# A change to a kernel

A Trainium2 kernel in raw Bass. Each change is traced through the code before it is run; then its result is given, and at the end why.

## The inputs

From the reference program:

~~~python
kernel_name = 'mk_adaln_d1_jaxref_r4_555c22'
~~~

The reference program's inputs, by name, type and shape:

~~~text
L0_attn_x: float32 [4, 512, 512]
L0_attn_Wq: float32 [512, 2048]
L0_attn_bq: float32 [2048]
L0_attn_Wk: float32 [512, 2048]
L0_attn_bk: float32 [2048]
L0_attn_Wv: float32 [512, 2048]
L0_attn_bv: float32 [2048]
L0_attn_Wo: float32 [2048, 512]
L0_attn_bo: float32 [512]
L0_ffn_gate_weight: float32 [8, 512]
L0_ffn_w_gate: float32 [8, 352, 512]
L0_ffn_w_up: float32 [8, 352, 512]
L0_ffn_w_down: float32 [8, 512, 352]
L0_ffn_sw_gate: float32 [704, 512]
L0_ffn_sw_up: float32 [704, 512]
L0_ffn_sw_down: float32 [512, 704]
L0_c: float32 [4, 512]
L0_wmod: float32 [512, 3072]
~~~

## The kernel

This version passes the check below. Parts that the changes do not touch are left out, as marked.

~~~python
from contextlib import ExitStack
import numpy as np
import concourse.bass as bass
from concourse import mybir
F32 = mybir.dt.float32
F32R = mybir.dt.float32r
I32 = mybir.dt.int32
U32 = mybir.dt.uint32
ALU = mybir.AluOpType
ACT = mybir.ActivationFunctionType
AX_X = mybir.AxisListType.X
P = 128
D = 512
DC = D // P
B = 4
T = 512
TT = T // P
# ... lines 18 to 20 left out
HP = H // 2
HD = H * P
NIT = HP * B
TRI = TT * (TT + 1) // 2 * P
E = 8
# ... lines 26 to 30 left out
WE = 2 * DC * F + FC * D
# ... lines 32 to 61 left out
UNITS = [("q", 2), ("q", 3), ("k", 0), ("q", 4), ("k", 1), ("q", 5), ("k", 2), ("q", 6), ("k", 3), ("q", 7),
         ("k", 4), ("k", 5), ("k", 6), ("k", 7)]
NU = len(UNITS)
HALVES = [(i, s) for i in range(NU - 2) for s in range(2)] + [(NU - 2, 0), (NU - 1, 0), (NU - 2, 1), (NU - 1, 1)]
NV = len(HALVES)
K_NO = {v: k for k, v in enumerate([v for v, (i, _) in enumerate(HALVES) if UNITS[i][0] == "k"])}
NK = len(K_NO)
# ... lines 69 to 72 left out
SUMS = {2 * i - 3: i for i in range(2, NU)}
# ... lines 74 to 111 left out
def adaln_layer(nc, x, wq, bq, wk, bk, wv, bv, wo, bo, gate_t, wexp, c_t, wmod, ident_in, causal_in,
                tri_in, coef_in, out):
    ctx = ExitStack()
    with ctx:
        def sem(name):
            return ctx.enter_context(nc.semaphore(name))
# ... lines 118 to 129 left out
        bank = [ctx.enter_context(nc.psum_tensor(f"bank{i}", [P, T], F32)) for i in range(8)]
        ident = sbuf(ctx, "ident", [P, P])
# ... lines 132 to 136 left out
        bo_b = sbuf(ctx, "bo_b", [P, D])
        acc = sbuf(ctx, "acc", [P, NT, D])
# ... lines 139 to 145 left out
        rstd = sbuf(ctx, "rstd", [P, TT])
# ... lines 147 to 155 left out
        ct = [acc_cols[:, at:at + T] for at in (DC * D + 2 * T, DC * D + 3 * T)]
        e1_s, g_s, w_s, u_s = (acc_cols[:, 2 * DC * D + k * T:2 * DC * D + (k + 1) * T] for k in range(4))
# ... lines 158 to 181 left out
        ln_rs0 = sbuf(s1, "ln_rstd_seed", [P, B, TT])
        s1.close()
        ring = [k_ring[:, e] for e in range(3)]
# ... lines 185 to 198 left out
        wv_raw = sbuf(s2, "wv_raw", [P, DC, 2 * P])
        q_raw = sbuf(s2, "q_raw", [P, H, 64])
        wv_hi = sbuf(s2, "wv_hi", [P, DC, 2 * P], F32R)
        wv_lo = sbuf(s2, "wv_lo", [P, DC, 2 * P], F32R)
# ... lines 203 to 234 left out
        xin = sbuf(s3, "xin", [P, 2, D])
# ... lines 236 to 288 left out
        mod_full = sem("mod_full")
# ... lines 290 to 311 left out
        ul_ok = sem("unit_lo_ok")
# ... lines 313 to 315 left out
        w_full = sem("product_full")
# ... lines 317 to 319 left out
        kh_ok = sem("k_hi_parts")
        kl_ok = sem("k_lo_parts")
        k_st = [sem(f"k_st{e}") for e in range(3)]
        wv_ld = sem("wv_ld")
        wo_ld = sem("wo_ld")
        k_ld = [sem("k_ld_even"), sem("k_ld_odd")]
        wv_ok = sem("wv_ok")
        wv_hi_ok = sem("wv_hi_ok")
        wo_ok = sem("wo_ok")
        acc_ok = sem("acc_ok")
        q_ld = sem("q_ld")
        q_ok = sem("q_split")
        v_full = sem("v_full")
# ... lines 333 to 352 left out
        bo_ld = sem("bo_ld")
# ... lines 354 to 359 left out
        c_seed = sem("c_seed")
        c_xn = sem("c_xn")
# ... lines 362 to 364 left out
        h2_ok = sem("h2_ok")
        h2_st = sem("h2_st")
# ... lines 367 to 370 left out
        xin_ld = [sem("xin_ld0"), sem("xin_ld1")]
# ... lines 372 to 407 left out
        def wait_apart(eng, *waits):
            waits = [(s, v if isinstance(v, int) else eng.to_reg(v)) for s, v in waits]
            eng.wait_ge(c_ld, 16)
            for s, v in waits:
                eng.wait_ge(s, v)
# ... lines 413 to 416 left out
        def walk_steps(eng, step):
            step(0, 0, True, False)
            with eng.Fori(0, HP - 1) as p:
# ... lines 420 to 431 left out
        rows_t = rows_d.rearrange("(t p) d -> p t d", p=P)
        y_t = y_d.rearrange("(t p) d -> p t d", p=P)
        q_v = q_d.rearrange("b j p t -> p b j t")
        k_v = k_d.rearrange("n p k h t -> p n (k h t)")
        def stage1_over(eng):
# ... lines 437 to 443 stand in the diff
                    (half_ok, sum_count(v, (None, G_SUM, W_SUM, C22, C11, C12, C21)[k])))
        @block.sync
        def _(sp):
# ... lines 447 to 457 left out
            sp.dma_start(ident[:, :], ident_in).then_inc(const_ld, 16)
# ... lines 459 to 464 left out
            sp.wait_ge(mod_full, 1)
# ... lines 466 to 480 left out
            def load_h(k):
                for which, part in enumerate((h_hi, h_lo)):
                    sp.dma_start(part[:, (2 * k + 1) * DC:(2 * k + 1) * DC + 2, :].bitcast(F32), h_d[k, which])                      .then_inc(h_ld, 16)
            def plain(b):
# ... lines 485 to 489 left out
                if b == 1:
                    store_mod(3)
                    sp.wait_ge(mod_full, 3)
                    mod_weights(2, w_x)
            def half(v):
                i, s = HALVES[v]
                kind, pair = UNITS[i]
                if v in RAW:
                    sp.wait_ge(ul_ok, 2 * (RAW[v] - 2) + 1)
                    sp.wait_ge(sum_ok, 4 * (RAW[v] - 1))
                    raw_weights(RAW[v])
                if v - 2 in MOD_AFTER:
                    m = MOD_AFTER[v - 2]
                    store_mod(m)
                    if m < 5:
                        sp.wait_ge(mod_full, MOD_ORDER.index(m) + 1)
                        mod_weights(MOD_ORDER[MOD_ORDER.index(m) + 1], w_x)
                b0, b1 = 2 * s, 2 * s + 1
                if kind == "q":
                    for ready, b, h, slot in (((half_ok, sum_count(v, C22)), b1, 1, 3),
                                              ((half_ok, sum_count(v, C11)), b0, 0, 0),
                                              ((half_ok, sum_count(v, C12)), b1, 0, 1),
                                              ((half_ok, sum_count(v, C21)), b0, 1, 2)):
                        sp.wait_ge(*ready)
                        store_q(b, pair * 2 + h, slot)
                else:
                    kv = K_NO[v]
                    for k, (done, count, b, h) in enumerate(((k22_ok, kv + 1, b1, 1), (kl_ok, 3 * kv + 1, b0, 0),
                                                             (kl_ok, 3 * kv + 2, b1, 0), (kl_ok, 3 * kv + 3, b0, 1))):
                        e = (4 * kv + k) % 3
                        sp.wait_ge(done, count)
                        sp.dma_start(k_d[pair * B + b, :, :, h, :], ring[e].bitcast(F32)).then_inc(k_st[e], 16)
                if v == 3:
                    sp.dma_start(bo_b[:, :], bo.to_broadcast([P, D])).then_inc(bo_ld, 16)
# ... lines 524 to 538 stand in the diff
                sp.dma_start(q_raw[:, :, :], q_v[:, b, :, bass.ds(p * 64, 64)]).then_inc(q_ld, 16)
            def load_k(n, s):
                sp.dma_start(k_both[s][:, :, :, :].bitcast(F32).rearrange("p k h t -> p (k h t)").unsqueeze(1),
# ... lines 542 to 549 stand in the diff
            sp.dma_start(wo_raw[:, :, :], wo_v[:, 0:2, :]).then_inc(wo_ld, 16)
            for s in range(2):
                sp.dma_start(ch_raw[:, s, :], wexp[:, s * CH:(s + 1) * CH]).then_inc(ch_ld[s], 16)
            def load_mods(b):
                sp.wait_ge(v_full, (NIT - B + b) * 2 + 2)
                sp.dma_start(mods[:, b, :, :].rearrange("p k d -> p (k d)"),
                             mod_d[b:b + 1, 2 * D:6 * D].to_broadcast([P, 4 * D])).then_inc(mods_ld[b], 16)
            def load_xr(b):
                if b:
                    sp.wait_ge(x1_ok, b)
                sp.dma_start(xr[:, :, :], x_t[:, b * TT:(b + 1) * TT, :]).then_inc(xr_ld, 16)
            def store_h2(b):
                sp.wait_ge(h2_ok, b * TT + TT)
                sp.dma_start(rows_t[:, b * TT:(b + 1) * TT, :], h2[:, :, :]).then_inc(h2_st, 16)
            def load_shared(k, at, end):
                src = slice(E * WE + at, E * WE + end)
                for w, wx_d in ((w_hi, wx_hi_d), (w_lo, wx_lo_d)):
                    if k == 0:
                        sp.dma_start(w[:, 0:WUA].bitcast(F32).rearrange("p (c n) -> p c n", c=DC)[:, :, 0:F],
                                     wx_d[:, src].rearrange("p (c n) -> p c n", c=DC)).then_inc(we_ld[k], 16)
                    else:
                        to = slice(at + DC * E, end + DC * E)
                        sp.dma_start(w[:, to].bitcast(F32), wx_d[:, src]).then_inc(we_ld[k], 16)
            def step(p, b, first, last):
                n = p * B + b
                tail = b - 1 if isinstance(p, int) and p == HP - 1 else -1
                if tail == 2:
                    sp.wait_ge(wv_ok, HP)
                    sp.wait_ge(q_ok, NIT * 2)
# ... lines 579 to 581 left out
                if not last:
# ... lines 583 to 585 left out
                    sp.wait_ge(q_ok, n * 2 + 2)
                    load_q(p if b < B - 1 else p + 1, (b + 1) % B)
                if b == 1 and not (isinstance(p, int) and p == HP - 1):
                    nxt = (p + 1) * 2 * P
                    sp.wait_ge(wv_ok, p + 1)
                    sp.dma_start(wv_raw[:, :, :], wv_v[:, :, bass.ds(nxt, 2 * P)]).then_inc(wv_ld, 16)
                    sp.wait_ge(wo_ok, p + 1)
                    sp.dma_start(wo_raw[:, :, :], wo_v[:, bass.ds((p + 1) * 2, 2), :]).then_inc(wo_ld, 16)
                for q in range(4):
                    c, s = n * 4 + q, q % 2
                    sp.wait_ge(ch_ok, c + 1)
                    sp.dma_start(wx_hi_d[:, bass.ds(c * CH, CH)], ch_hi[:, s, :].bitcast(F32)).then_inc(ch_st[s], 16)
# ... lines 598 to 606 stand in the diff
                            sp.wait_ge(ch_st[k], 16 * (NCH - 4))
# ... lines 608 to 616 stand in the diff
            def load_w(e, s):
                sp.dma_start(w_hi[:, s * W1:s * W1 + WE].bitcast(F32), wx_hi_d[:, e * WE:(e + 1) * WE]).then_inc(w_ld[s], 16)
                sp.dma_start(w_lo[:, s * W1:s * W1 + WE].bitcast(F32), wx_lo_d[:, e * WE:(e + 1) * WE]).then_inc(w_ld[s], 16)
            store_h2(1)
            sp.wait_ge(wo_add, NIT * TT)
# ... lines 622 to 624 left out
            store_h2(2)
            store_h2(3)
# ... lines 627 to 642 left out
            def store_y(r, s):
                sp.wait_ge(y_ev, r + 1)
                sp.dma_start(y_t[:, bass.ds(r, 1), :], y_sb[:, s, :].unsqueeze(1)).then_inc(y_st[s], 16)
# ... lines 646 to 652 left out
            for i, t in enumerate(GATHER):
                sp.wait_ge(f_ok, i + 1)
                sp.dma_start(out_t[:, t, :], acc[:, t, :]).then_inc(out_st, 16)
            sp.wait_ge(out_st, 16 * NT)
        @block.gpsimd
        def _(pool):
            pool.memset(mh[:, :], -0.5).then_inc(mh_ok, 1)
            pool.wait_ge(mh_ok, 1)
            def seed(b):
                pool.wait_ge(ln_var, b + 1)
                pool.tensor_tensor(ln_rs0[:, b, :], ln_ve[:, b, :], mh[:, :], ALU.pow).then_inc(ln_seed, 1)
            def sums(i):
                w, k = raw[i % 2], 4 * i
                pool.wait_ge(raw_ld[i % 2], 16 * (i // 2 + 1))
                pool.wait_ge(*((ul_ok, 2 * i) if i else (mod_full, 2)))
                w11, w12, w21, w22 = (w[:, c:c + 2, h * P:(h + 1) * P] for h in range(2) for c in (0, 2))
                pool.tensor_tensor(s_raw[:, 0], w21, w22, ALU.add).then_inc(sum_ok, 1)
                pool.tensor_tensor(s_raw[:, 2], w11, w21, ALU.subtract).then_inc(sum_ok, 1)
                pool.wait_ge(sum_ok, k + 1)
                pool.tensor_tensor(s_raw[:, 1], s_raw[:, 0], w11, ALU.subtract).then_inc(sum_ok, 1)
                pool.wait_ge(sum_ok, k + 3)
                pool.tensor_tensor(s_raw[:, 3], w12, s_raw[:, 1], ALU.subtract).then_inc(sum_ok, 1)
            seed(0)
            pool.wait_ge(wq0_ld, 16)
            pool.tensor_copy(wq0_hi, stage[2]).then_inc(wq0_hi_ok, 1)
            seed(1)
            seed(2)
# ... lines 680 to 695 stand in the diff
            def run(what, base):
                for k, (raw, hi, lo, waits, done) in enumerate(what):
                    wait_apart(pool, *waits)
# ... lines 699 to 713 stand in the diff
                def scaled(t):
                    a = acc[:, b * TT + t, :]
                    pool.wait_ge(wo_add, (NIT - B + b) * TT + t + 1)
                    pool.tensor_tensor(a, a, mods[:, b, 0, :], ALU.mult).then_inc(x1_scaled, 1)
                pool.wait_ge(mods_ld[b], 16)
                scaled(0)
                for t in range(TT):
                    if t + 1 < TT:
                        scaled(t + 1)
                    a = acc[:, b * TT + t, :]
# ... lines 724 to 727 left out
            def c_seed_of(b):
                pool.wait_ge(c_var, b + 1)
                pool.tensor_tensor(rs0[:, :], ve[:, :], mh[:, :], ALU.pow).then_inc(c_seed, 1)
                pool.wait_ge(c_seed, b * C_SEED + 1)
                pool.tensor_tensor(nt1[:, :], rs0[:, :], rs0[:, :], ALU.mult).then_inc(c_seed, 1)
                pool.wait_ge(c_seed, b * C_SEED + 2)
                pool.tensor_tensor(nt2[:, :], nt1[:, :], ve[:, :], ALU.mult).then_inc(c_seed, 1)
                pool.wait_ge(c_seed, b * C_SEED + 3)
                pool.tensor_scalar(nt1[:, :], nt2[:, :], -0.5, 1.5, ALU.mult, ALU.add).then_inc(c_seed, 1)
                pool.wait_ge(c_seed, b * C_SEED + 4)
                pool.tensor_tensor(rstd[:, :], nt1[:, :], rs0[:, :], ALU.mult).then_inc(c_seed, 1)
            def step(p, b, first, last):
                n = p * B + b
                base = base_of(p, b)
                k = 0
                at_end = isinstance(p, int) and p == HP - 1
                tail = b - 1 if at_end else -1
                def split_q(h):
                    run([(q_in[:, h], q_nat_hi[:, h], q_nat_lo[:, h],
                                [(q_ld, n * 16 + 32), (s_full, n * 6 + (3 * h + 3))], q_ok)], base + k)
                if not last:
                    split_q(0)
                    k += 1
                if b == 0:
# ... lines 752 to 754 left out
                    run([(wo_raw[:, :, :], wo_hi[:, :, :], wo_lo[:, :, :], waits, wo_ok)], base + k)
                    k += 1
                for q in range(4):
                    c, s = n * 4 + q, q % 2
                    waits = [(ch_ld[s], n * 32 + (q // 2 + 1) * 16)]
                    if not (first and q < 2):
                        waits.append((ch_st[s], n * 64 + (q // 2) * 32))
                    run([(ch_raw[:, s, :], ch_hi[:, s, :], ch_lo[:, s, :], waits, ch_ok)], base + k)
                    k += 1
# ... lines 764 to 779 stand in the diff
            pool.memset(ones[:, :], 1.0).then_inc(ones_ok, 1)
            def add_y(t, n, s):
                wait_apart(pool, (y_gb, n + 1))
                pool.tensor_tensor(acc[:, bass.ds(t, 1), :], acc[:, bass.ds(t, 1), :], y_sb[:, s, :].unsqueeze(1),
                                   ALU.add).then_inc(y_add, 1)
            def quad0(b, hidden, first):
                for i in range(TT):
# ... lines 787 to 789 left out
                    if hidden and i == 1:
                        c_seed_of(b + 2)
# ... lines 792 to 804 left out
            pool.wait_ge(h2_st, 16 * B)
            def gather_x(r):
                n = r + R0
                pool.wait_ge(xt_full, n - 1)
                pool.indirect_dma_start(
                    out=xin[:, n % 2, :], out_offset=None, in_=rows_d,
# ... lines 811 to 843 left out
        def _(act):
            act.wait_ge(c_ld, 16)
            act.activation(c_silu[:, :, :], c_in[:, :, :], ACT.Silu).then_inc(silu_c, 1)
            for m in range(2):
                act.wait_ge(mod_full, m + 1)
                act.activation(mod_row[m], bank[6][0:B, :], ACT.Copy).then_inc(mod_ev, 1)
            def hidden(b, i):
# ... lines 851 to 854 left out
                src = bank[2 + i if b == 0 else 4 + i % 2]
                for c in range(DC):
                    ins = act.activation(hr[:, b % 2, c, i * P:(i + 1) * P], src[:, c * P:(c + 1) * P], ACT.Identity,
                                         bias=modc[:, 0, c, b:b + 1], scale=modc[:, 1, c, b:b + 1])
                ins.then_inc(hf_a, 1)
            def high(b, i):
                act.wait_ge(*hidden_ok(b, i))
                act.activation(h_hi[:, b * DC:(b + 1) * DC, i * P:(i + 1) * P], hr[:, b % 2, :, i * P:(i + 1) * P],
                               ACT.Copy).then_inc(hhi_ok, 1)
            def t_high(k, parts):
                for j in parts:
# ... lines 866 to 869 left out
                    act.activation(t_part(j, k, 0), t_raw(j), ACT.Copy).then_inc(t_hi_ok, 1)
            def unit_high(i):
# ... lines 872 to 875 left out
                elif i >= 2:
                    act.wait_ge(w_full, 7 * (2 * (i - 2) + 2))
                act.activation(nat[0][s], raw[i % 2], ACT.Copy).then_inc(uh_ok, 1)
                act.wait_ge(sum_ok, 4 * i + 4)
                act.activation(s_w[0][s], s_raw, ACT.Copy).then_inc(uh_ok, 1)
# ... lines 881 to 894 left out
            def plain(b):
                for j in range(4):
# ... lines 897 to 903 left out
                    if b == 0 and j == 3:
                        unit_high(0)
                        act.wait_ge(mod_full, 3)
                        act.activation(mod_row[3], bank[6][0:B, :], ACT.Copy).then_inc(mod_ev, 1)
                        t_high(0, (2, 3, 4))
                    if b == 2 and j == 1:
                        batch(3)
                    if b == 3 and j == 1:
# ... lines 912 to 917 stand in the diff
                if v:
                    act.wait_ge(half_ok, sum_count(v - 1, C11))
                    if v - 1 in K_NO:
                        act.wait_ge(kl_ok, 3 * K_NO[v - 1] + 1)
                else:
                    act.wait_ge(wq0_ok, 1)
                act.wait_ge(w_full, 7 * v + 1)
                act.activation(e1_s, bank[half_banks(v)[0]][:, :], ACT.Copy).then_inc(e1_ok, 1)
                if v in PREPARE:
# ... lines 927 to 935 stand in the diff
                            act.wait_ge(t_ok, 8)
                        act.wait_ge(half_ok, sum_count(v, done))
# ... lines 938 to 946 stand in the diff
                    h, rows = i // 3, S_PARTS[i % 3]
                    if i % 3 == 0 and not (first and m is n):
                        act.wait_ge(pt_full, m * 6 + (3 * h - 3))
                    act.wait_ge(s_neg, m * 6 + (i + 1))
                    for r in rows:
                        at = ROW_AT[r] - ROW_AT[rows[0]]
                        ins = act.activation(prob[:, h, ROW_AT[r]:ROW_AT[r] + (r + 1) * P],
                                             bank[2 + i % 2][:, at:at + (r + 1) * P], ACT.Exp,
# ... lines 955 to 957 left out
                def normalise(i, m):
                    h, rows = i // 3, S_PARTS[i % 3]
                    act.wait_ge(inv_ok, m * 6 + (i + 1))
                    for r in rows:
                        part = prob[:, h, ROW_AT[r]:ROW_AT[r] + (r + 1) * P]
                        ins = act.activation(part, part, ACT.Copy, scale=row_inv[:, h, r:r + 1])
                    ins.then_inc(p_ok, 1)
                def v_part(g):
                    if g == 0 and not first:
                        act.wait_ge(o_full, n * 2)
                    act.wait_ge(v_full, n * 2 + (g + 1))
                    act.activation(v_hi[:, 2 * g:2 * g + 2, :], bank[g][:, :].rearrange("p (i n) -> p i n", i=2),
                                   ACT.Copy).then_inc(v_hi_ok, 1)
                def pt_part(h, g):
# ... lines 972 to 974 left out
                    act.activation(pt_hi[:, h, PT_AT[g]:PT_AT[g] + PT_LEN[g]], bank[PT_BANKS[g]][:, 0:PT_LEN[g]],
                                   ACT.Copy).then_inc(pt_hi_ok, 1)
                def o_part(h):
                    free = [(wo_full, n * TT)] if h == 0 and not first else []
                    wait_apart(act, *free, (o_full, n * 2 + (h + 1)))
# ... lines 980 to 990 stand in the diff
                if not first:
                    v_part(0)
                normalise(1, n)
# ... lines 994 to 996 left out
                if first:
                    for e in range(3):
                        act.wait_ge(k_st[e], 16 * len([k for k in range(4 * NK) if k % 3 == e]))
                pt_part(0, 0)
                pt_part(0, 1)
                exps(5, n)
# ... lines 1003 to 1026 stand in the diff
            def xt_part(n, s):
                act.wait_ge(xt_full, n + 1)
                act.activation(xt_hi[:, s], bank[2][:, :].rearrange("p (c n) -> p c n", c=DC), ACT.Copy)\
                   .then_inc(xt_hi_ok, 1)
            def job(n, s, prev, nxt, tile=None, batch=None, route=False):
                act.wait_ge(gt_full, n + 1)
                if route:
                    act.activation(lg[:, bass.ds(n, 1), :], bank[0][:, F:WGA].unsqueeze(1), ACT.Copy).then_inc(lg_ok, 1)
# ... lines 1035 to 1041 left out
                if batch is not None:
                    wait_apart(act, (h2_st, batch * 16 + 16))
                if tile is not None:
                    load_xin(n + 3, 1 - s, tile)
                if prev == "routed":
                    y_part(n - 1, 1 - s)
            def ht_part(m):
                act.wait_ge(ht_full, m + 1)
                for f in range(FC):
                    ins = act.activation(ht_hi[0:FK[f], f, :], bank[3][0:FK[f], f * P:(f + 1) * P], ACT.Copy)
                ins.then_inc(ht_hi_ok, 1)
            def y_part(m, s):
# ... lines 1054 to 1056 left out
                act.activation(y_sb[:, s, :], bank[4 + s][:, :], ACT.Copy).then_inc(y_ev, 1)
            def weigh_first(i):
                act.wait_ge(g_ld[i % TT], 32 * (i // TT + 1))
                act.activation(xr[:, i % TT, :], xr[:, i % TT, :], ACT.Copy,
                               scale=top_w[:, 0, GATHER[i]:GATHER[i] + 1]).then_inc(f_w1, 1)
            xt_part(0, 0)
            load_xin(2, 0, 2)
            def scores(k):
                tiles = ROUTES[k]
                act.wait_ge(rt_sub, k + 1)
                act.activation(sc[:, tiles, :], ra[:, tiles, :], ACT.Exp).then_inc(rt_exp, 1)
# ... lines 1068 to 1098 left out
        def _(pe):
            def mm3(dst, terms):
                k, last = 0, 3 * len(terms) - 1
                for sh, sl, mh_, ml in terms:
                    for a, m in ((sh, mh_), (sh, ml), (sl, mh_)):
                        ins = pe.matmul(dst, a, m, start=(k == 0), stop=(k == last))
# ... lines 1105 to 1107 left out
            def mod_piece(m, w, to):
# ... lines 1109 to 1114 left out
                ins.then_inc(mod_full, 1)
            def transposes(b, i):
# ... lines 1117 to 1120 left out
                for c in range(DC):
                    dst = bank[4 + i % 2 if b else 2 + i]
                    ins = pe.transpose(dst[:, c * P:(c + 1) * P], xs[b][:, i, c * P:(c + 1) * P], ident[:, :])
# ... lines 1124 to 1128 left out
            for m in range(2):
                pe.wait_ge(mod_ev, m + 1)
                for c in range(DC):
                    ins = pe.transpose(bank[7][:, (m * DC + c) * B:(m * DC + c + 1) * B],
                                       mod_row[m][:, c * P:(c + 1) * P], ident[0:B, 0:B])
# ... lines 1134 to 1153 left out
            def half(v):
# ... lines 1155 to 1177 left out
                def product(j, ws, ms):
# ... lines 1179 to 1185 left out
                    ins.then_inc(w_full, 1)
# ... lines 1187 to 1189 left out
                pe.wait_ge(ul_ok, 2 * i + 1)
                product(0, plain_w(0, 0), rows(0))
                pe.wait_ge(ul_ok, 2 * i + 2)
# ... lines 1193 to 1210 left out
            stage1_order(plain, half)
            assert half_banks(NV - 1) == [7, 0, 1, 2, 4, 5, 3]
            pe.wait_ge(half_ok, sum_count(NV - 1, W_SUM))
# ... lines 1214 to 1222 left out
            def step(p, b, first, last):
                n = p * B + b
                def scores(i, m, s):
                    h, rows = i // 3, S_PARTS[i % 3]
                    if i % 3 == 0:
# ... lines 1228 to 1230 left out
                        pe.wait_ge(q_ok, m * 2 + (h + 1))
# ... lines 1232 to 1241 left out
                def values(t):
                    g, i = t // 2, t % 2
                    if i == 0:
                        pe.wait_ge(wv_ok, p + 1)
# ... lines 1246 to 1253 left out
                    if i == 1:
                        ins.then_inc(v_full, 1)
# ... lines 1256 to 1287 left out
                if first:
                    for t in range(TT):
                        values(t)
                    pe.wait_ge(half_ok, sum_count(NV - 1, C21))
# ... lines 1292 to 1324 left out
            def half(n, s, wofs, which, route):
                if which == 0:
                    pe.wait_ge(xt_ok, n + 1)
                if not (isinstance(n, int) and n == 0):
                    pe.wait_ge((silu_ok, mid_ok)[which], n)
                at = (WG, WUA if route else WU)[which]
                width = WGA if route and which == 0 else F
                mm3(bank[which][:, 0:width],
                    [(xt_hi[:, s, c, :], xt_lo[:, s, c, :], w_hi[:, wcol(wofs, at + c * width, width)],
                      w_lo[:, wcol(wofs, at + c * width, width)]) for c in range(DC)])\
                    .then_inc((gt_full, up_full)[which], 1)
# ... lines 1336 to 1372 left out
            pe.wait_ge(s_exp, NIT * 6)
# ... lines 1374 to 1378 left out
            pe.wait_ge(pt_ok, NIT * 6)
            pe.wait_ge(wo_add, NIT * TT - 2)
# ... lines 1381 to 1445 left out
        def _(dve):
# ... lines 1447 to 1451 left out
            def mod_piece(m, src):
                dst = mod_row[m]
                dve.wait_ge(mod_full, MOD_ORDER.index(m) + 1)
                dve.wait_ge(mod_st, 16 * (MOD_ORDER.index(m) - 2))
                if m == 4:
                    dve.tensor_scalar(dst, src, 1.0, None, ALU.add).then_inc(mod_ev, 1)
                else:
                    link(dve.tensor_scalar(mod_a, src, -1.0, None, ALU.mult))
                    link(dve.tensor_tensor(mod_a, mod_a, src, ALU.max))
                    link(dve.tensor_scalar(mod_a, mod_a, 0.25, None, ALU.max))
                    link(dve.tensor_scalar(mod_s, src, 0.0, 2.0, ALU.is_ge, ALU.mult))
# ... lines 1463 to 1476 left out
            def normalise(b):
                dve.wait_ge(ln_var, b + 1)
                dve.wait_ge(ln_seed, b + 1)
                seed = ln_rs0[:, b, :]
# ... lines 1481 to 1484 left out
                for i in range(TT):
                    dve.tensor_scalar(xs[b][:, i, :], xs[b][:, i, :], ln_mv[:, b, i, 0:1], rstd[:, i:i + 1],
                                      ALU.subtract, ALU.mult).then_inc(xn_ok, 1)
            def hidden(b, i):
# ... lines 1489 to 1491 left out
                src = bank[4 + i % 2 if b else 2 + i]
                for c in range(DC):
                    ins = dve.tensor_scalar(hr[:, b % 2, c, i * P:(i + 1) * P], src[:, c * P:(c + 1) * P],
                                            modc[:, 1, c, b:b + 1], modc[:, 0, c, b:b + 1], ALU.mult, ALU.add)
                ins.then_inc(hf_d, 1)
            def h_low(b, i):
                dve.wait_ge(hhi_ok, b * TT + (i + 1))
                to = (slice(None), slice(b * DC, (b + 1) * DC), slice(i * P, (i + 1) * P))
                dve.tensor_tensor(h_lo[to], hr[:, b % 2, :, i * P:(i + 1) * P], h_hi[to].bitcast(F32), ALU.subtract)\
                    .then_inc(hlo_ok, 1)
            def t_sums(k):
                h11, h21, h12, h22 = hr[:, 0, 0:2], hr[:, 0, 2:4], hr[:, 1, 0:2], hr[:, 1, 2:4]
                dve.wait_ge(hlo_ok, 2 * TT * (k + 1))
                dve.tensor_tensor(h12, h12, h11, ALU.subtract).then_inc(t_sum, 1)
                dve.wait_ge(t_sum, 4 * k + 1)
                dve.tensor_tensor(h22, h22, h12, ALU.subtract).then_inc(t_sum, 1)
                dve.wait_ge(t_sum, 4 * k + 2)
                dve.tensor_tensor(h11, h22, h11, ALU.subtract).then_inc(t_sum, 1)
                dve.tensor_tensor(h21, h21, h22, ALU.subtract).then_inc(t_sum, 1)
                dve.wait_ge(t_sum, 4 * k + 4)
            def t_low(k, parts):
                for j in parts:
                    dve.wait_ge(t_hi_ok, 4 * k + (2, 3, 4, 1).index(j) + 1)
                    dve.tensor_tensor(t_part(j, k, 1), t_raw(j), t_part(j, k, 0).bitcast(F32),
                                      ALU.subtract).then_inc(t_ok, 1)
            def unit_low(i):
                s = (i + 1) % 2
                dve.wait_ge(uh_ok, 2 * i + 1)
                dve.tensor_tensor(nat[1][s], raw[i % 2], nat[0][s].bitcast(F32), ALU.subtract).then_inc(ul_ok, 1)
            def sums_low(i):
                s = (i + 1) % 2
                dve.wait_ge(uh_ok, 2 * i + 2)
                dve.tensor_tensor(s_w[1][s], s_raw, s_w[0][s].bitcast(F32), ALU.subtract).then_inc(ul_ok, 1)
# ... lines 1525 to 1534 left out
            dve.tensor_tensor(wq0_lo, stage[2], wq0_hi.bitcast(F32), ALU.subtract).then_inc(wq0_ok, 1)
# ... lines 1536 to 1550 left out
            def half(v):
# ... lines 1552 to 1558 left out
                else:
                    d11, d12, d21, d22 = e1_s, ct[0], ct[1], g_s
# ... lines 1561 to 1563 left out
                def total(dst, src, bias_, part):
                    dve.scalar_tensor_tensor(out=dst, in0=src, scalar=bias_, in1=part, op0=ALU.add, op1=ALU.add)                        .then_inc(half_ok, 1)
                dve.wait_ge(e1_ok, v + 1)
                if v - 1 in K_NO:
                    dve.wait_ge(kh_ok, 4 * K_NO[v - 1] + 1)
                dve.wait_ge(w_full, 7 * v + 2)
                dve.tensor_tensor(g_s, p6, e1_s, ALU.add).then_inc(half_ok, 1)
                dve.wait_ge(half_ok, sum_count(v, G_SUM))
                dve.wait_ge(w_full, 7 * v + 3)
# ... lines 1573 to 1575 left out
                dve.wait_ge(w_full, 7 * v + 4)
# ... lines 1577 to 1586 left out
                dve.wait_ge(w_full, 7 * v + 5)
                total(d11, p2, ba, e1_s)
                if kind == "k":
                    n = 4 * K_NO[v]
                    dve.wait_ge(kh_ok, n + 1)
                    dve.tensor_tensor(ring[n % 3][:, 1, :], g_s, ring[n % 3][:, 0, :].bitcast(F32),
                                      ALU.subtract).then_inc(k22_ok, 1)
                free(1)
                if kind == "k" and K_NO[v]:
                    dve.wait_ge(kl_ok, 3 * K_NO[v])
                dve.wait_ge(half_ok, sum_count(v, U_SUM))
                dve.wait_ge(w_full, 7 * v + 6)
# ... lines 1599 to 1603 left out
                dve.wait_ge(w_full, 7 * v + 7)
# ... lines 1605 to 1610 left out
                if v == NV - 2:
                    dve.wait_ge(wv_ld, 16)
                    dve.tensor_copy(wv_hi[:, :, :], wv_raw[:, :, :]).then_inc(wv_hi_ok, 1)
                    dve.wait_ge(wv_hi_ok, 1)
                    dve.tensor_tensor(wv_lo[:, :, :], wv_raw[:, :, :], wv_hi[:, :, :].bitcast(F32), ALU.subtract)\
                       .then_inc(wv_ok, 1)
# ... lines 1617 to 1626 left out
            stage1_order(plain, half)
            stage1_over(dve)
            def low(dst, src, hi, bias, done):
                if bias is None:
                    dve.tensor_tensor(dst, src, hi.bitcast(F32), ALU.subtract).then_inc(done, 1)
                else:
                    dve.scalar_tensor_tensor(out=dst, in0=src, scalar=bias, in1=hi.bitcast(F32),
                                             op0=ALU.add, op1=ALU.subtract).then_inc(done, 1)
            def step(p, b, first, last):
                n = p * B + b
                def maxima(i, m):
                    h, rows = i // 3, S_PARTS[i % 3]
                    dve.wait_ge(s_full, m * 6 + (i + 1))
                    if len(rows) == 2:
                        diag = bank[2 + i % 2][:, 0:3 * P].rearrange("p (k n) -> p k n", k=3)[:, 0:3:2, :]
                        mask = causal[:, :].unsqueeze(1).to_broadcast([P, 2, P])
# ... lines 1643 to 1669 left out
                def o_part(h):
                    dve.wait_ge(o_hi_ok, n * 2 + (h + 1))
                    low(o_lo[:, h, :], bank[6 + h][:, :], o_hi[:, h, :], bv_c[:, bass.ds(p * 2 + h, 1)], o_ok)
                def add(i):
                    if not first:
# ... lines 1675 to 1680 stand in the diff
                    maxima(0, n)
                    maxima(1, n)
                    invert(0, n)
                if not first:
                    v_part(0)
                invert(1, n)
                maxima(2, n)
                add(0)
                add(1)
# ... lines 1690 to 1730 stand in the diff
                dve.wait_ge(wo_full, m * TT + (i + 1))
                t = b * TT + i
                src = bank[out_banks(m)[i]]
                dve.tensor_tensor(acc[:, t, :], acc[:, t, :], src[:, :], ALU.add).then_inc(wo_add, 1)
            def c_stats(b, t):
                dve.wait_ge(x1_ok, b + 1)
                dve.bn_stats(stat[:, t, :], acc[:, b * TT + t, :]).then_inc(c_stat, 1)
            def c_moments(b):
                dve.wait_ge(c_stat, b * TT + TT)
                for t in range(TT):
                    ins = dve.bn_aggr(mv[:, t, :], stat[:, t, :])
                ins.then_inc(c_chain, 1)
                dve.wait_ge(c_chain, b + 1)
                dve.tensor_scalar(ve[:, :], mv[:, :, 1], EPS, None, ALU.add).then_inc(c_var, 1)
            def c_rstd(b):
                dve.wait_ge(c_seed, b * C_SEED + C_SEED)
                if b:
                    dve.wait_ge(h2_st, b * 16)
            def c_rows(b, t):
                dve.scalar_tensor_tensor(out=h2[:, t, :], in0=acc[:, b * TT + t, :], scalar=mv[:, t, 0:1],
                                         in1=mods[:, b, 2, :], op0=ALU.subtract, op1=ALU.mult).then_inc(c_xn, 1)
                dve.wait_ge(c_xn, b * TT + (t + 1))
                dve.scalar_tensor_tensor(out=h2[:, t, :], in0=h2[:, t, :], scalar=rstd[:, t:t + 1],
                                         in1=mods[:, b, 1, :], op0=ALU.mult, op1=ALU.add).then_inc(h2_ok, 1)
# ... lines 1755 to 1758 left out
            dve.tensor_tensor(g_lo[:, :, :], g_raw[:, :, :], g_hi[:, :, :].bitcast(F32), ALU.subtract)\
# ... lines 1760 to 1763 left out
            def ht_part(m):
                dve.wait_ge(ht_hi_ok, m + 1)
                for f in range(FC):
                    ins = dve.tensor_tensor(ht_lo[0:FK[f], f, :], bank[3][0:FK[f], f * P:(f + 1) * P],
                                            ht_hi[0:FK[f], f, :].bitcast(F32), ALU.subtract)
# ... lines 1769 to 1771 left out
            def y_part(m, s, b):
# ... lines 1773 to 1775 left out
                dve.tensor_tensor(y_sb[:, s, :].unsqueeze(1), bank[4 + s][:, :].unsqueeze(1),
# ... lines 1777 to 1791 left out
            c_rstd(1)
            add_out(NIT - 1, B - 1, 0)
            xt_part(0, 0)
            for i in range(1, TT):
                add_out(NIT - 1, B - 1, i)
                c_rows(1, i - 1)
            c_rows(1, TT - 1)
            def quad0(b):
                for i in range(TT):
                    n = b * TT + i
                    job(n, i % 2, None if n == 0 else "shared", True, b_prev=b if i else b - 1)
                    if i == 0:
                        for t in range(TT):
                            c_stats(b + 2, t)
                    if i == 1:
                        c_moments(b + 2)
                    if i == 2:
                        c_rstd(b + 2)
                        c_rows(b + 2, 0)
                        c_rows(b + 2, 1)
                    if i == 3:
                        c_rows(b + 2, 2)
                        c_rows(b + 2, 3)
# ... lines 1815 to 1820 left out
            def bt(a, tiles):
                return a.unsqueeze(2).to_broadcast([P, tiles.stop - tiles.start, E])
# ... lines 1823 to 1827 left out
            def less_max(tiles):
                dve.wait_ge(lg_ok, tiles.stop)
                link(dve.tensor_reduce(r1[:, 0, tiles], lg[:, tiles, :], AX_X, ALU.max))
                dve.tensor_tensor(ra[:, tiles, :], lg[:, tiles, :], bt(r1[:, 0, tiles], tiles),
                                  ALU.subtract).then_inc(rt_sub, 1)
# ... lines 1833 to 1866 left out
            def tiles_of():
                total = cum_et[:, :, NT - 1:NT]
                link(dve.tensor_tensor(over[:, :, :], total.to_broadcast([P, E, NT]),
# ... lines 1870 to 1872 left out
            def first_tiles():
                link(dve.tensor_tensor_scan(e1[:, 2, :], cf("one_e", E), e1[:, 1, :], 0.0, ALU.mult, ALU.add))
                link(dve.tensor_tensor(e1[:, 3, :], e1[:, 2, :], e1[:, 1, :], ALU.subtract))
                link(dve.tensor_tensor(cum_et[:, :, :], cum_et[:, :, :], cnt_et[:, :, :], ALU.subtract))
            def slots_of():
                link(dve.scalar_tensor_tensor(
                    out=over[:, :, :], in0=e1[:, 3, :].unsqueeze(2).to_broadcast([P, E, NT]), scalar=float(P),
# ... lines 1880 to 1892 left out
            def tile_match(c):
                link(dve.tensor_tensor(tile_eq[:, c, :, :],
                                       cf("slot_tile", NOH).unsqueeze(1).to_broadcast([P, NT, NOH]),
                                       pos_f[:, c, 1, :].unsqueeze(2).to_broadcast([P, NT, NOH]), ALU.is_equal))
                dve.tensor_tensor(tile_hot[:, c, :, :], tile_eq[:, c, :, :],
                                  cf("token", NT).unsqueeze(2).to_broadcast([P, NT, NOH]),
                                  ALU.mult).then_inc(tile_hot_ok, 1)
            def lanes(c, half_):
                tiles = slice(half_ * (NT // 2), (half_ + 1) * (NT // 2))
                dve.tensor_tensor(lane_hot[:, c, tiles, :],
                                  cf("lane", P).unsqueeze(1).to_broadcast([P, NT // 2, P]),
                                  pos_f[:, c, 0, tiles].unsqueeze(2).to_broadcast([P, NT // 2, P]),
# ... lines 1905 to 1908 left out
            def begun():
                tiles = cf("tiles", NSLOT * E, "p (j e) -> p j e", dict(e=E))
                first_ = e1[:, 3, :].unsqueeze(1).to_broadcast([P, NSLOT, E])
# ... lines 1912 to 1919 left out
            def table():
# ... lines 1921 to 1923 left out
                link(dve.tensor_tensor(j_f[:, 4, 1:], count, j_f[:, 0, 0:NSLOT], ALU.subtract))
                link(dve.tensor_scalar(tab[:, 0, :], j_f[:, 3, 1:], -1.0, 1.0, ALU.mult, ALU.add))
                link(dve.tensor_tensor(j_f[:, 5, 1:], count, odd, ALU.subtract))
# ... lines 1927 to 1930 left out
                dve.tensor_tensor(tab[:, 4, :], j_f[:, 4, 1:], tab[:, 5, :], ALU.subtract).then_inc(tab_ok, 1)
# ... lines 1932 to 1952 left out
            dve.wait_ge(h2_st, 16 * B)
# ... lines 1954 to 1984 left out
            def finish_tile(i):
# ... lines 1986 to 1989 left out
                dve.tensor_tensor(acc[:, t, :], acc[:, t, :], a, ALU.add).then_inc(f_ok, 1)
# ... lines 1991 to 2048 left out
~~~

## The check

Each version is built for the chip and then run in the instruction-level simulator with its race detector on. The run must end, and the outputs must be finite and agree with the reference within bounds. A version can fail by a data race, a semaphore race, a deadlock, NaN or inf, wrong values, a read of memory that it has not written, or a refusal by the build. The simulator fills memory that was never written with NaN and refuses most reads of bytes that still belong to an earlier tile. The race detector takes semaphore waits and drains, with what follows from them, as order. Queue order serves between TensorE's matmuls and transposes, except in the row-tile case below; on another engine it does not order a compute instruction's write after an earlier compute instruction's read, whatever the distance. It also counts as data races, when nothing orders them, two engines on one PSUM bank and 32-partition quadrant, reads included; two matmuls from different row tiles of one tiling mode into one bank and quadrant; and two Pool instructions in which different Q7 cores both read or both write the same 16 partitions, the cores being counted from each operand's start partition. A wait on an engine's compute instruction covers its earlier compute instructions. Most reads of SBUF or PSUM bytes last written under another tensor's name are refused, padding included.

## Change 1, to the kernel above

~~~diff
--- before.py
+++ after.py
@@ -437,7 +437,6 @@
             eng.wait_ge(w_full, 7 * NV)
             eng.wait_ge(half_ok, sum_count(NV - 1, C21))
             eng.wait_ge(k22_ok, NK)
-            eng.wait_ge(kl_ok, 3 * NK)
             eng.wait_ge(mod_ev, 6)
         def reader(v, k):
             return ((e1_ok, v + 1) if k == 0 else
@@ -524,15 +523,14 @@
                 if v == NV - 3:
                     sp.wait_ge(w_full, 7 * (NV - 2))
                     sp.dma_start(wv_raw[:, :, :], wv_v[:, :, 0:2 * P]).then_inc(wv_ld, 16)
-                    load_h(0)
-                if v == NV - 2:
                     for e in range(3):
-                        sp.wait_ge(k_st[e], 16 * stored(e, NK - 4))
+                        sp.wait_ge(k_st[e], 16 * stored(e, 4))
                     sp.dma_start(k_even[:, :, :, :].bitcast(F32).rearrange("p k h t -> p (k h t)"), k_v[:, 0, :])\
                       .then_inc(k_ld[0], 16)
                     for s in range(4):
                         sp.wait_ge(q_st[s], 16 * len(Q_NO))
                     load_q(0, 0)
+                    load_h(0)
             def stored(e, halves):
                 return len([k for k in range(4 * halves) if k % 3 == e])
             def load_q(p, b):
@@ -542,8 +540,6 @@
                              k_v[:, bass.ds(n, 1), :]).then_inc(k_ld[s], 16)
             stage1_order(plain, half)
             stage1_over(sp)
-            for e in range(3):
-                sp.wait_ge(k_st[e], 16 * stored(e, NK))
             load_k(1, 1)
             sp.wait_ge(h_ld, 32)
             load_h(1)
@@ -598,9 +594,17 @@
                     sp.dma_start(wx_lo_d[:, bass.ds(c * CH, CH)], ch_lo[:, s, :].bitcast(F32)).then_inc(ch_st[s], 16)
                     if not (last and q >= 2):
                         sp.dma_start(ch_raw[:, s, :], wexp[:, bass.ds((c + 2) * CH, CH)]).then_inc(ch_ld[s], 16)
-                    if tail >= 0 and q == 1:
+                    if tail >= 0 and q == 0:
                         load_mods(tail)
+                        if tail < 2:
+                            load_xr(tail)
+                    if last and q == 1:
+                        store_h2(0)
                         load_xr(tail)
+                        sp.wait_ge(v_full, NIT * 2)
+                        sp.wait_ge(h2_st, 16)
+                        for k in range(2):
+                            sp.dma_start(xin[:, k, :].unsqueeze(1), rows_t[:, k:k + 1, :]).then_inc(xin_ld[k], 16)
                     if last and q == 2:
                         sp.wait_ge(v_full, NIT * 2)
                         for k in range(2):
@@ -608,9 +612,9 @@
                         load_shared(0, WG, WU)
                         load_shared(1, WU, WD)
                         load_shared(2, WD, WE)
-                if tail == 1:
-                    store_h2(0)
             sp.wait_ge(mod_st, 4 * 16)
+            for e in range(3):
+                sp.wait_ge(k_st[e], 16 * stored(e, NK))
             walk_steps(sp, step)
             load_mods(3)
             load_xr(3)
@@ -680,16 +684,6 @@
             sums(0)
             sums(1)
             seed(3)
-            def half(v):
-                if v in SUMS:
-                    sums(SUMS[v])
-                if v in K_NO:
-                    for k, src in ((1, e1_s), (2, ct[0]), (3, ct[1])):
-                        n = 4 * K_NO[v] + k
-                        e = n % 3
-                        pool.wait_ge(kh_ok, n + 1)
-                        pool.tensor_tensor(ring[e][:, 1, :], src, ring[e][:, 0, :].bitcast(F32),
-                                           ALU.subtract).then_inc(kl_ok, 1)
             q_nat_hi = q_hi[:, :, :].rearrange("p h (r j) -> p h r j", j=H)
             q_nat_lo = q_lo[:, :, :].rearrange("p h (r j) -> p h r j", j=H)
             q_in = q_raw[:, :, :].rearrange("p j (h r) -> p h r j", h=2)
@@ -699,15 +693,26 @@
                     pool.tensor_copy(hi, raw).then_inc(split_hi, 1)
                     pool.wait_ge(split_hi, base + (k + 1))
                     pool.tensor_tensor(lo, raw, hi.bitcast(F32), ALU.subtract).then_inc(done, 1)
+            def half(v):
+                if v in SUMS:
+                    sums(SUMS[v])
+                if v in K_NO:
+                    if v == NV - 1:
+                        pool.wait_ge(w_full, 7 * NV)
+                        run([(q_in[:, 0], q_nat_hi[:, 0], q_nat_lo[:, 0], [(q_ld, 16)], q_ok),
+                             (q_in[:, 1], q_nat_hi[:, 1], q_nat_lo[:, 1], [], q_ok)], 0)
+                    for k, src in ((1, e1_s), (2, ct[0]), (3, ct[1])):
+                        n = 4 * K_NO[v] + k
+                        e = n % 3
+                        pool.wait_ge(kh_ok, n + 1)
+                        pool.tensor_tensor(ring[e][:, 1, :], src, ring[e][:, 0, :].bitcast(F32),
+                                           ALU.subtract).then_inc(kl_ok, 1)
             SPB = [7, 6, 6, 7]
             SPP = sum(SPB)
             def base_of(p, b):
                 return p * SPP + 2 + sum(SPB[:b])
             stage1_order(lambda b: None, half)
             stage1_over(pool)
-            run([
-                (q_in[:, 0], q_nat_hi[:, 0], q_nat_lo[:, 0], [(q_ld, 16)], q_ok),
-                (q_in[:, 1], q_nat_hi[:, 1], q_nat_lo[:, 1], [], q_ok)], 0)
             for e in range(3):
                 pool.wait_ge(k_st[e], 16 * len([k for k in range(4 * NK) if k % 3 == e]))
             def c_pre(b):
@@ -764,16 +769,16 @@
                     if q == 1 and not last:
                         split_q(1)
                         k += 1
-                if tail == 1:
-                    c_seed_of(0)
+                    if q == 1 and b == 3 and not at_end:
+                        run([(wv_raw[:, :, :], wv_hi[:, :, :], wv_lo[:, :, :],
+                                    [(wv_ld, p * 16 + 32), (v_full, n * 2 + 2)], wv_ok)], base + k)
+                        k += 1
+                    if q == 1 and tail == 1:
+                        c_seed_of(0)
+                if last:
+                    c_seed_of(1)
                 if tail >= 0:
                     c_pre(tail)
-                if last:
-                    c_seed_of(1)
-                if b == 3 and not at_end:
-                    run([(wv_raw[:, :, :], wv_hi[:, :, :], wv_lo[:, :, :],
-                                [(wv_ld, p * 16 + 32), (v_full, n * 2 + 2)], wv_ok)], base + k)
-                    k += 1
                 assert at_end or k == SPB[b]
             walk_steps(pool, step)
             pool.wait_ge(wo_add, NIT * TT)
@@ -912,6 +917,9 @@
                         t_high(1, (2, 3, 4))
                     if b % 2 and j == 3:
                         t_high(b // 2, (1,))
+            def bias_rows(b):
+                act.activation(acc[:, b * TT:(b + 1) * TT, :], bo_b[:, :].unsqueeze(1).to_broadcast([P, TT, D]),
+                               ACT.Copy).then_inc(acc_ok, 1)
             def half(v):
                 i, s = HALVES[v]
                 kind, pair = UNITS[i]
@@ -927,9 +935,18 @@
                     unit_high(PREPARE[v])
                 if v == 0:
                     batch(2)
+                if v == NV - 3:
+                    act.wait_ge(bo_ld, 16)
+                    act.wait_ge(ul_ok, 2 * NU)
+                    bias_rows(0)
+                if v == NV - 2:
+                    act.wait_ge(mod_full, 6)
+                    bias_rows(3)
                 if kind == "k":
                     for k, (done, src) in enumerate(((C22, g_s), (C11, e1_s), (C12, ct[0]), (C21, ct[1]))):
                         n = 4 * K_NO[v] + k
+                        if n == 4 * NK - 1:
+                            act.activation(ln_rs0[:, 0, 0:1], ident[:, 0:1], ACT.Exp)
                         if n >= 3:
                             act.wait_ge(k_st[n % 3], 16 * (n // 3))
                         elif n == 0:
@@ -938,9 +955,6 @@
                         act.activation(ring[n % 3][:, 0, :], src, ACT.Copy).then_inc(kh_ok, 1)
             stage1_order(plain, half)
             stage1_over(act)
-            def bias_rows(b):
-                act.activation(acc[:, b * TT:(b + 1) * TT, :], bo_b[:, :].unsqueeze(1).to_broadcast([P, TT, D]),
-                               ACT.Copy).then_inc(acc_ok, 1)
             def step(p, b, first, last):
                 n = p * B + b
                 def exps(i, m):
@@ -980,11 +994,8 @@
                     act.activation(o_hi[:, h, :], bank[6 + h][:, :], ACT.Identity,
                                    bias=bv_c[:, bass.ds(p * 2 + h, 1)]).then_inc(o_hi_ok, 1)
                 if first:
-                    act.wait_ge(bo_ld, 16)
                     v_part(0)
-                    bias_rows(0)
                     v_part(1)
-                    bias_rows(1)
                     exps(0, n)
                     exps(1, n)
                     normalise(0, n)
@@ -1003,24 +1014,20 @@
                 pt_part(0, 2)
                 normalise(5, n)
                 if first:
+                    act.wait_ge(kl_ok, 3 * NK)
+                    bias_rows(1)
                     bias_rows(2)
-                    bias_rows(3)
                 else:
                     v_part(1)
                 for g in range(3):
                     pt_part(1, g)
+                o_part(0)
                 if not last:
                     exps(0, n + 1)
-                o_part(0)
-                if last:
-                    act.wait_ge(v_full, NIT * 2)
-                    act.wait_ge(h2_st, 16)
-                    load_xin(0, 0, 0)
-                    load_xin(1, 1, 1)
+                o_part(1)
                 if not last:
                     exps(1, n + 1)
                     normalise(0, n + 1)
-                o_part(1)
             def load_xin(m, s, tile):
                 act.dma_start(xin[:, s, :].unsqueeze(1), rows_t[:, bass.ds(tile, 1), :]).then_inc(xin_ld[s], 16)
             walk_steps(act, step)
@@ -1675,6 +1682,7 @@
                         add_out(n - 1, (b - 1) % B, i)
                 norm2 = isinstance(p, int) and p == HP - 1 and b == 2
                 norm3 = isinstance(p, int) and p == HP - 1 and b == 3
+                norm = norm2 or norm3
                 if first:
                     v_part(0)
                     v_part(1)
@@ -1690,41 +1698,42 @@
                 invert(2, n)
                 maxima(3, n)
                 add(2)
+                if norm:
+                    c_stats(b - 2, 0)
                 invert(3, n)
                 maxima(4, n)
                 add(3)
+                if norm:
+                    c_stats(b - 2, 1)
                 invert(4, n)
                 maxima(5, n)
+                if norm:
+                    c_stats(b - 2, 2)
+                    c_stats(b - 2, 3)
+                    c_moments(b - 2)
+                if norm3:
+                    c_rows(0, 2)
+                    c_rows(0, 3)
                 pt_part(0, 0)
                 pt_part(0, 1)
                 invert(5, n)
                 pt_part(0, 2)
                 if not first:
                     v_part(1)
-                if norm2:
-                    for t in range(TT):
-                        c_stats(b - 2, t)
-                    c_moments(b - 2)
                 for g in range(3):
                     pt_part(1, g)
                 if not last:
                     maxima(0, n + 1)
-                if norm2:
-                    c_rstd(b - 2)
-                    c_rows(b - 2, 0)
                 o_part(0)
-                if norm3:
-                    for t in range(TT):
-                        c_stats(b - 2, t)
                 if not last:
                     maxima(1, n + 1)
+                o_part(1)
+                if not last:
                     invert(0, n + 1)
-                if norm3:
-                    c_moments(b - 2)
-                o_part(1)
                 if norm2:
-                    for t in range(1, TT):
-                        c_rows(b - 2, t)
+                    c_rstd(0)
+                    c_rows(0, 0)
+                    c_rows(0, 1)
                 if first:
                     dve.wait_ge(acc_ok, B)
             def add_out(m, b, i):
~~~

### Trace

1. Hunks, in order.
- `stage1_over`: drops `eng.wait_ge(kl_ok, 3 * NK)`.
- SP `half`: at `v == NV - 3` it now loads `k_even` and q item 0, with `load_h(0)` last; the `k_st` wait becomes `stored(e, 4)`.
- SP: the full `k_st` waits move from before `load_k(1, 1)` to before `walk_steps`.
- SP `step`: `load_mods`/`load_xr` move to q == 0 for tail 0 and 1; on the last step, q == 1 stores h2 batch 0, loads `xr`, and loads `xin` 0 and 1 (ACT did this before).
- Pool: `half` moves below `run` and splits q item 0 at `NV - 1`; the wv split and `c_seed_of(0)` move into q == 1; `c_seed_of(1)` moves ahead of `c_pre(2)`.
- ACT: `bias_rows` moves earlier for 0 and 3, later for 1; a dummy Exp writes `ln_rs0`; the `o_part`/`exps` order changes.
- DVE: `c_stats`, `c_moments` and `c_rows` are interleaved differently, and `c_rows(0, 2)` and `c_rows(0, 3)` move into the b = 3 step.

2. `bias_rows` against the stage-1 scratch. Columns of `acc` per batch number TT*D = 2048. By `ct`'s definition the two tiles sit at 3072 to 4095, and `e1_s, g_s, w_s, u_s` at 4096 to 6143. Batch 1 covers 2048 to 4095 and batch 2 covers 4096 to 6143. Does the removed `kl_ok` wait expose Pool's reads of these? Both calls now follow `act.wait_ge(kl_ok, 3 * NK)`, and Pool's last reads of `e1_s` and `ct` carry `kl_ok`. Batches 0 and 3 miss these columns; the early calls wait `ul_ok` at 2*NU and `mod_full` at 6. What else lives at 0 to 2047 is not printed. `acc_ok` still totals 4, matching `dve.wait_ge(acc_ok, B)`.

3. Early K load. `k_v[:, 0, :]` is pair 0, b = 0; `load_k(1, 1)` reads pair 0, b = 1. Unit ("k", 0) is unit 2, so its halves have K numbers 0 and 1, covering stores 0 to 7. `stored(e, 4)` counts stores 0 to 15, so both DRAM reads follow their stores. Later pairs are read inside the walk, after the full waits. The bytes under `k_even` and `k_odd` are on left-out lines.

4. Pool's early q split at `NV - 1`: does it deadlock? It waits `w_full` 7*NV and `q_ld` 16. SP issues `load_q(0, 0)` at `NV - 3`. PE's products in half `NV - 1` need ACT's e1 copy, which waits `kl_ok` of the previous K half, issued by Pool before this split. No printed wait closes a cycle. `run` bases 0 and 1 give `split_hi` 1 and 2, as `base_of(0, 0)` = 2 expects.

5. The dummy Exp writes `ln_rs0[:, 0, 0:1]` after `s1.close()`. Whichever later tensor shares those bytes is on left-out lines; this stays an open risk and no verdict rests on it.

6. Attention reorder. DVE: `maxima(0, n+1)`, `o_part(0)`, `maxima(1, n+1)`, `o_part(1)`, `invert(0, n+1)`. ACT: `o_part(0)`, `exps(0, n+1)`, `o_part(1)`, `exps(1, n+1)`, `normalise(0, n+1)`. `exps(0)` needs `s_neg` from `maxima(0)`, issued earlier on DVE; DVE `o_part(0)` needs `o_hi_ok` from ACT's `o_part(0)`, already ahead. `normalise(0)` needs `inv_ok` from `invert(0)`, which follows `o_part(1)`. This closes for ACT and DVE.

7. Norm at b = 2. The wait for `c_seed_of(0)` on `c_var` 1 comes from DVE's `c_moments(0)` after `maxima(5, n)`. Pool has already run `split_q(1)`, and `c_stats(0, t)` needs `x1_ok` 1 from `c_pre(0)` at Pool's b = 1. `load_xr(0)` is issued at b = 1, q == 0. No cycle. DVE then runs `c_rstd(0)`, `c_rows(0, 0)`, `c_rows(0, 1)`; rows 2 and 3 remain unwritten.

8. Norm at b = 3 on DVE. `norm` is true with b - 2 = 1, so the order is `c_stats(1, 0..3)`, `c_moments(1)`, and only then `c_rows(0, 2)` and `c_rows(0, 3)`. `c_moments(1)` writes `dve.bn_aggr(mv[:, t, :], stat[:, t, :])` for t = 0 to 3. Is `mv` per batch? Its index is t alone, and `c_rows` reads `scalar=mv[:, t, 0:1]` with no batch index. So rows 2 and 3 of batch 0 subtract batch 1's mean: a finite, wrong normalisation.

9. The same delay touches `rstd`. Pool's `c_seed_of(1)` starts at `pool.wait_ge(c_var, b + 1)`, which is `c_var` 2. The increment is on `ve` in `c_moments(1)`, ahead of the two remaining `c_rows` on DVE. Pool then chains on its own `c_seed` (C_SEED+1 to C_SEED+4) and writes `pool.tensor_tensor(rstd[:, :], nt1[:, :], rs0[:, :], ALU.mult)`. Meanwhile DVE reads `rstd[:, t:t + 1]`, t = 2 and 3, in the second instruction of each `c_rows`. All of `c_seed_of` is printed and holds no wait on `h2_ok` or `c_xn`.

10. Could another path order that Pool write? SP's `store_h2(0)` waits `h2_ok` 4, so SP at last-step q == 1 is after both reads. Pool's q = 2 needs `ch_ld[0]`, issued by SP at q = 0, and `ch_st[0]` of q = 0. Pool's q = 3 needs `ch_ld[1]` for chunk c+2 and `ch_st[1]` of q = 1; both DMAs are issued by SP before the new block at q == 1. Pool's last step splits no q, and `c_pre(2)` comes after `c_seed_of(1)`. So no chain reaches from DVE's reads to Pool's write. The engines run unsynchronised except through semaphores, as the Trainium skill's overview page says, so this is write-after-read with no order.

11. The reverse direction is also open: DVE has no wait making the reads come after Pool's write either, since `c_rstd(0)` covers only the first `c_seed` chain. If Pool is early, the rows also use batch 1's `rstd`.

12. The remaining h2 and `xin` handling. `store_h2(0)` gives `h2_st` 16; SP waits for it before reading `rows_t[:, 0:1]` and `[:, 1:2]`, and `c_rstd(1)` waits `h2_st` 16 before overwriting `h2`. SP's wait on `h2_ok` 4 needs DVE's mid b = 3 work, which needs `x1_ok` 2 from Pool's previous step; no cycle through SP follows.

13. Ranking. Two faults come from one move of `c_rows(0, 2)` and `c_rows(0, 3)` behind `c_moments(1)`. The stale `mv` gives wrong values on every schedule but shows only when outputs are compared. The unordered `rstd` pair, Pool write against DVE read, lacks an ordering wait on every schedule, and the race detector meets it while the run is still going. The forecast is a data race on `rstd`, with wrong values behind it.

Verdict before the run: it fails with a data race (chance of passing: 3 in 100).

### Result

The version failed with a data race.

~~~text
RaceCondition: Single-core race (core 0)
WRITE(rstd) without proper synchronization with prior op READ(rstd) which is DVE instruction #1674, but this WRITE is only synchronized with DVE instructions through #1672.
Prior Instruction I-12636 : DVE TensorScalarPtr wait:S[c_xn]>=3 out=[dt.float32@h2_set+1024:[[2048, 128], [1, 512]]] in=[dt.float32@h2_set+1024:[[2048, 128], [1, 512]], dt.float32@rstd_set+2:[[4, 128], [1, 1]], dt.float32@mods_set+512:[[8192, 128], [1, 512]]] op0=AluOpType.mult reverse0=False op1=AluOpType.add reverse1=False apply_transpose=False is_tensor_scalar_addr=False is_scalar_tensor_tensor=True is_tensor_tensor_scan=False negate_second_output=False  update:S[h2_ok]++1
Current Instruction I-1964 :  PL TensorTensor wait:S[c_seed]>=9 out=[dt.float32@rstd_set:[[4, 128], [1, 4]]] in=[dt.float32@newton1_set:[[4, 128], [1, 4]], dt.float32@rstd_seed_set:[[4, 128], [1, 4]]] op=AluOpType.mult  update:S[c_seed]++1
~~~

## Trying a fix

Steps 8 and 9 found it: the READ of `rstd_set+2`, DVE #1674, waiting `c_xn` 3, is `c_rows(0, 2)`; Pool's WRITE, waiting `c_seed` 9, is `c_seed_of(1)`. Both rows must precede `c_moments(1)`, whose `c_var` releases Pool and whose `bn_aggr` overwrites `mv`.

~~~diff
--- before.py
+++ after.py
@@ -1708,11 +1708,11 @@
                 invert(4, n)
                 maxima(5, n)
+                if norm3:
+                    c_rows(0, 2)
+                    c_rows(0, 3)
                 if norm:
                     c_stats(b - 2, 2)
                     c_stats(b - 2, 3)
                     c_moments(b - 2)
-                if norm3:
-                    c_rows(0, 2)
-                    c_rows(0, 3)
                 pt_part(0, 0)
                 pt_part(0, 1)
~~~

Pool's wait for `c_var` 2 now covers both reads of `rstd`, and the `c_xn` waits inside `c_rows` put the reads of `mv` before `bn_aggr`. Counts keep their order, and the rows wait on nothing that Pool or SP issues later, so no cycle arises. The remaining risk is what the first race hid: the `xin` loads moved to SP may lack an order against bytes on left-out lines. A pass is more likely than not. Chance of passing: 80 in 100.

The patched version passed the check.

The run confirms that the order holds in the simulator; the patched version was not run on a chip. The patch cures both faults, on `rstd` and on `mv`, and adds no wait. The two batch-0 rows stay in the b = 3 step, where the change put them. No other printed place needs mending. The moved `xin` loads passed along with the rest, but no run tested them alone.

## Why change 1 failed

The deciding rule is the check's: a wait on an engine's compute instruction covers that instruction and the earlier compute instructions on that engine, and nothing issued after it.

Before the change, all the batch-0 rows were issued in the b = 2 step, so the batch-1 `c_var` increment came after them and ordered Pool's write behind their reads.

A chip would give wrong values too (not run). The Trainium skill's overview page says that the engines synchronise only through semaphores, and the batch-1 mean has by then replaced the one that both rows need.

The trace in hindsight. Steps 8, 9 and 10 hold and decide the case. Step 8's fault, batch 1's mean in rows 2 and 3, is certain from program order, but its values were never compared, since the race stopped the run first. The failing result does not settle the open risks. The patched version keeps the moved `bias_rows`, the early K load, Pool's early q split, the dummy Exp and the reordered attention, so its pass closes steps 2 to 6 for the simulator only. Steps 2, 3 and 5 leaned on left-out lines for the bytes beneath `acc`, `k_even` and `ln_rs0`; step 6 left PE's order untraced.

To carry over. When a batch's last reads are moved past the next batch's statistics, check that buffers indexed without the batch, here `mv` and `rstd`, are not rewritten first, and that some wait orders the other engine's write after those reads, for example on an increment that follows them.
